# A change to a kernel

A Trainium2 kernel in Tile for eight cores. Each change is traced through the code before it is run; then its result is given, and at the end why.

## The inputs

From the reference program:

~~~python
kernel_name = 'mk_seq_preln_d1_jaxref_r4_40e712'
~~~

The reference program's inputs, by name, type and shape, before any split over the cores:

~~~text
L0_attn_x: bfloat16 [8, 512, 256]
L0_attn_ln1_w: bfloat16 [256]
L0_attn_ln1_b: bfloat16 [256]
L0_attn_q_w: bfloat16 [64, 256]
L0_attn_q_b: bfloat16 [64]
L0_attn_k_w: bfloat16 [64, 256]
L0_attn_k_b: bfloat16 [64]
L0_attn_v_w: bfloat16 [256, 256]
L0_attn_v_b: bfloat16 [256]
L0_attn_o_w: bfloat16 [256, 256]
L0_attn_o_b: bfloat16 [256]
L0_attn_ln2_w: bfloat16 [256]
L0_attn_ln2_b: bfloat16 [256]
L0_attn_f1_w: bfloat16 [1024, 256]
L0_attn_f1_b: bfloat16 [1024]
L0_attn_f2_w: bfloat16 [256, 1024]
L0_attn_f2_b: bfloat16 [256]
L0_ffn_W_fc: bfloat16 [1024, 256]
L0_ffn_ln_w: bfloat16 [1024]
L0_ffn_ln_b: bfloat16 [1024]
L0_ffn_W_proj: bfloat16 [256, 1024]
~~~

## The kernel

This version passes the check below. Lines that stand in the diff are not repeated here, as marked.

~~~python
import concourse.bass as bass
import concourse.tile as tile
from concourse import mybir
from concourse.masks import make_identity
FP = mybir.dt.float32
BF = mybir.dt.bfloat16
ACT = mybir.ActivationFunctionType
ALU = mybir.AluOpType
AX = mybir.AxisListType
PSUM = bass.MemoryType.PSUM
GROUP = [list(range(8))]
EPS = 1e-5
CORES = ("core_a", "core_b", "hbm")
def input_shard_spec():
    return {
        "L0_attn_x": (CORES, None, None),
        "L0_attn_f1_w": (CORES, None),
        "L0_attn_f1_b": (CORES,),
        "L0_attn_f2_w": (None, CORES),
        "L0_ffn_W_fc": (CORES, None),
        "L0_ffn_W_proj": (None, CORES),
        "L0_ffn_ln_w": (CORES,),
        "L0_ffn_ln_b": (CORES,),
    }
def kernel(tc, ins, outs):
    nc = tc.nc
    with (
        tc.tile_pool(name="const", bufs=1) as cp,
        tc.tile_pool(name="work", bufs=2) as wp,
        tc.tile_pool(name="ptr", bufs=2, space=PSUM) as ptr,
        tc.tile_pool(name="pmm", bufs=4, space=PSUM) as pmm,
# ... lines 32 to 97 stand in the diff
    w12f = cp.tile([128, 8, 257], FP, name="w12f")
    m2f = cp.tile([128, 260], FP, name="m2f")
    w34f = cp.tile([128, 8, 260], FP, name="w34f")
# ... lines 101 to 392 stand in the diff
~~~

## The check

Each version is built for the chip and then run in the instruction-level simulator with its race detector on. The run must end, and the outputs must be finite and agree with the reference within bounds. A version can fail by a data race, a semaphore race, a deadlock, NaN or inf, wrong values, a read of memory that it has not written, or a refusal by the build. The simulator fills memory that was never written with NaN and refuses most reads of bytes that still belong to an earlier tile. Tile gives a tile its slot at its first write; tiles of one tag take their slots in the order in which the code first writes them, while other ready work may be reordered; a deadlock over slots is found when the kernel is built.

## Change 1, to the kernel above

~~~diff
--- before.py
+++ after.py
@@ -32,66 +32,88 @@
         tc.tile_pool(name="psm", bufs=2, space=PSUM) as psm,
     ):
         body(tc, nc, ins, outs, cp, wp, ptr, pmm, psm)
+class InOrder:
+    def __init__(self, tc, eng):
+        self.tc, self.eng, self.last = tc, eng, None
+    def pin(self, ins):
+        if self.last is not None:
+            self.tc.add_manual_dep(
+                ins.ins, self.last.ins.name,
+                mybir.DependencyInfo(mybir.DependencyClass.NoSync, mybir.DependencyReason.DATA),
+                reason="keep_in_program_order",
+            )
+        self.last = ins
+        return ins
+    def __getattr__(self, name):
+        f = getattr(self.eng, name)
+        def call(*a, **k):
+            return self.pin(f(*a, **k))
+        return call
 def body(tc, nc, ins, outs, cp, wp, ptr, pmm, psm):
     out = outs[0]
     x = ins["L0_attn_x"]
     g = lambda n: ins["L0_attn_" + n]
-    V, S, G, T = nc.vector, nc.scalar, nc.gpsimd, nc.tensor
+    V, S, G, T, Y = (InOrder(tc, e) for e in (nc.vector, nc.scalar, nc.gpsimd, nc.tensor, nc.sync))
+    plan = []
+    def at(t, fn, *a):
+        plan.append((t, len(plan), fn, a))
     ident = cp.tile([128, 128], BF, name="ident")
-    make_identity(nc, ident[:])
+    G.memset(ident[:], 1.0)
+    G.affine_select(out=ident[:], in_=ident[:], compare_op=ALU.is_equal, fill=0.0, base=0,
+                    pattern=[[1, 128]], channel_multiplier=-1)
     nhalf = cp.tile([128, 4], FP, name="nhalf")
     V.memset(nhalf[:], -0.5)
     ones = cp.tile([128, 128], BF, name="ones")
     V.memset(ones[:], 1.0)
     onesf = cp.tile([128, 128], FP, name="onesf")
     V.memset(onesf[:], 1.0)
-    epsr = cp.tile([1, 1], FP, name="epsr")
-    V.memset(epsr[:], 1e-6)
     vt = cp.tile([128, 4, 257], BF, name="vt")
     V.memset(vt[:, :, 256:257], 1.0)
     xs = cp.tile([128, 4, 256], BF, name="xs")
     xsrc = x[0, :, :].rearrange("(c p) d -> p c d", p=128)
-    nc.sync.dma_start(xs[:, 0, :], xsrc[:, 0, :])
-    nc.sync.dma_start(xs[:, 1, :], xsrc[:, 1, :])
+    ow = cp.tile([128, 2, 256], BF, name="ow")
+    vw = cp.tile([128, 2, 256], BF, name="vw")
     qk = cp.tile([128, 256], BF, name="qk")
-    nc.sync.dma_start(qk[0:64, :], g("q_w")[:, :])
-    nc.sync.dma_start(qk[64:128, :], g("k_w")[:, :])
-    ow = cp.tile([128, 2, 256], BF, name="ow")
-    nc.sync.dma_start(ow[:], g("o_w")[:, :].rearrange("(k p) d -> p k d", p=128))
-    vw = cp.tile([128, 2, 256], BF, name="vw")
-    nc.sync.dma_start(vw[:], g("v_w")[:, :].rearrange("(k p) d -> p k d", p=128))
-    nc.sync.dma_start(xs[:, 2:4, :], xsrc[:, 2:4, :])
+    f1n = cp.tile([128, 256], BF, name="f1n")
+    f2n = cp.tile([128, 2, 128], BF, name="f2n")
     fpn = cp.tile([128, 2, 256], BF, name="fpn")
-    nc.sync.dma_start(fpn[:, 0, :], ins["L0_ffn_W_fc"][:, :])
-    nc.sync.dma_start(fpn[:, 1, :].rearrange("p (k h) -> p k h", k=2),
-                      ins["L0_ffn_W_proj"][:, :].rearrange("(k p) h -> p k h", p=128))
-    f1n = cp.tile([128, 256], BF, name="f1n")
-    nc.sync.dma_start(f1n[:], g("f1_w")[:, :])
-    f2n = cp.tile([128, 2, 128], BF, name="f2n")
-    nc.sync.dma_start(f2n[:], g("f2_w")[:, :].rearrange("(k p) h -> p k h", p=128))
     obr = cp.tile([128, 256], BF, name="obr")
-    nc.sync.dma_start(obr[:], g("o_b")[:].unsqueeze(0).to_broadcast([128, 256]))
-    va = cp.tile([128, 7], BF, name="va")
+    f2br = cp.tile([128, 256], BF, name="f2br")
+    va = cp.tile([128, 5], BF, name="va")
+    vo = cp.tile([128, 2], BF, name="vo")
+    vb = cp.tile([128, 7], BF, name="vb")
     def col(t, i, v, n, eng):
         eng.dma_start(t[:, i:i + n], v[:].rearrange("(k p) -> p k", k=n))
     with nc.allow_non_contiguous_dma(reason="vector columns"):
-        col(va, 0, g("ln1_w"), 2, nc.gpsimd)
-        col(va, 2, g("ln1_b"), 2, nc.gpsimd)
-        col(va, 4, g("v_b"), 2, nc.gpsimd)
-        nc.gpsimd.dma_start(va[0:64, 6:7], g("q_b")[:].unsqueeze(1))
-        nc.gpsimd.dma_start(va[64:128, 6:7], g("k_b")[:].unsqueeze(1))
-        vb = cp.tile([128, 7], BF, name="vb")
-        col(vb, 0, g("ln2_w"), 2, nc.sync)
-        col(vb, 2, g("ln2_b"), 2, nc.sync)
-        col(vb, 4, g("f1_b"), 1, nc.sync)
-        col(vb, 5, ins["L0_ffn_ln_w"], 1, nc.sync)
-        col(vb, 6, ins["L0_ffn_ln_b"], 1, nc.sync)
-    f2br = cp.tile([128, 256], BF, name="f2br")
-    nc.sync.dma_start(f2br[:], g("f2_b")[:].unsqueeze(0).to_broadcast([128, 256]))
+        Y.dma_start(xs[:, 0, :], xsrc[:, 0, :])
+        Y.dma_start(ow[:], g("o_w")[:, :].rearrange("(k p) d -> p k d", p=128))
+        Y.dma_start(qk[0:64, :], g("q_w")[:, :])
+        Y.dma_start(qk[64:128, :], g("k_w")[:, :])
+        Y.dma_start(vw[:], g("v_w")[:, :].rearrange("(k p) d -> p k d", p=128))
+        Y.dma_start(xs[:, 1, :], xsrc[:, 1, :])
+        Y.dma_start(xs[:, 2:4, :], xsrc[:, 2:4, :])
+        col(vo, 0, g("v_b"), 2, Y)
+        Y.dma_start(f1n[:], g("f1_w")[:, :])
+        Y.dma_start(f2n[:], g("f2_w")[:, :].rearrange("(k p) h -> p k h", p=128))
+        Y.dma_start(obr[:], g("o_b")[:].unsqueeze(0).to_broadcast([128, 256]))
+        col(vb, 0, g("ln2_w"), 2, Y)
+        col(vb, 2, g("ln2_b"), 2, Y)
+        col(vb, 4, g("f1_b"), 1, Y)
+        Y.dma_start(fpn[:, 0, :], ins["L0_ffn_W_fc"][:, :])
+        Y.dma_start(fpn[:, 1, :].rearrange("p (k h) -> p k h", k=2),
+                    ins["L0_ffn_W_proj"][:, :].rearrange("(k p) h -> p k h", p=128))
+        Y.dma_start(f2br[:], g("f2_b")[:].unsqueeze(0).to_broadcast([128, 256]))
+        col(vb, 5, ins["L0_ffn_ln_w"], 1, Y)
+        col(vb, 6, ins["L0_ffn_ln_b"], 1, Y)
+        col(va, 0, g("ln1_w"), 2, G)
+        col(va, 2, g("ln1_b"), 2, G)
+        G.dma_start(va[0:64, 4:5], g("q_b")[:].unsqueeze(1))
+        G.dma_start(va[64:128, 4:5], g("k_b")[:].unsqueeze(1))
     mask = cp.tile([128, 128], BF, name="mask")
-    G.memset(mask[:], 1.0)
-    G.affine_select(out=mask[:], in_=mask[:], compare_op=ALU.is_ge, fill=0.0, base=0,
-                    pattern=[[1, 128]], channel_multiplier=-1)
+    identf = cp.tile([128, 128], FP, name="identf")
+    def mk_mask():
+        G.affine_select(out=mask[:], in_=ones[:], compare_op=ALU.is_ge, fill=0.0, base=0,
+                        pattern=[[1, 128]], channel_multiplier=-1)
     gs = cp.tile([128, 2], FP, name="gs")
     gr = cp.tile([128, 8, 2], FP, name="gr")
     m1f = cp.tile([128, 257], FP, name="m1f")
@@ -101,292 +123,351 @@
     m1, w12, m2, w34 = (t[:].bitcast(BF) for t in (m1f, w12f, m2f, w34f))
     o = [cp.tile([128, 256], BF, name=f"o{c}") for c in range(4)]
     every = [cp.tile([128, 8, 256], BF, name=f"every{c}") for c in range(4)]
+    vaf = cp.tile([128, 6], FP, name="vaf")
+    vbf = cp.tile([128, 7], FP, name="vbf")
+    qkT = cp.tile([128, 2, 128], BF, name="qkT")
+    woT = cp.tile([128, 2, 256], BF, name="woT")
+    wvo = cp.tile([128, 2, 256], BF, name="wvo")
+    vbo = cp.tile([1, 256], BF, name="vbo")
+    def four(shape, dt, nm, n=4):
+        return [cp.tile(shape, dt, name=f"{nm}{c}") for c in range(n)]
+    xn = four([128, 256], BF, "xn")
+    y0 = four([128, 256], BF, "y0")
+    xf = four([128, 256], BF, "xf")
+    y1 = four([128, 256], FP, "y1")
+    res = four([128, 256], FP, "res")
+    hn = four([128, 256], BF, "hn")
+    x1 = four([128, 256], FP, "x1")
+    x1l = four([128, 256], FP, "x1l")
+    zn = four([128, 256], BF, "zn")
+    xnT = four([128, 2, 128], BF, "xnT")
+    hnT = four([128, 2, 256], BF, "hnT", 2)
+    znT = four([128, 2, 256], BF, "znT", 2)
+    phq = four([64, 128], BF, "phq")
+    phk = four([64, 128], BF, "phk")
+    g1 = four([128, 8, 256], BF, "g1", 2)
+    g2 = four([128, 8, 256], BF, "g2", 2)
+    g2s = four([128, 8, 256], BF, "g2s", 2)
+    mv0 = four([128, 2], FP, "mv0")
+    mv1 = four([128, 2], FP, "mv1")
+    mv2 = four([128, 2], FP, "mv2")
+    tt = four([128, 4], FP, "tt")
+    rs = four([128, 5], FP, "rs")
+    csr = cp.tile([128, 256], FP, name="csr")
+    lbr = cp.tile([128, 256], FP, name="lbr")
     with tc.collective(replica_groups=GROUP, sems=7,
                        shared_outs=[gr[:], w12f[:], w34f[:]] + [e[:] for e in every]) as cc:
         def bcast(i, dst, src):
             inc = cc.remote_dma_broadcast_einops(dst, src, remote_sem=cc.sems[i], repeat="R p f -> S p R f")
+            G.pin(cc.last_trigger)
             cc.wait_inc(cc.sems[i], inc, acquire=[dst])
-        def stats(src):
+        def power(c, i):
+            G.tensor_tensor(rs[c][:, i:i + 1], tt[c][:, i:i + 1], nhalf[:, 0:1], ALU.pow)
+        def stats(src, mv, c, i, m_=1.0, a_=EPS):
             st = wp.tile([128, 6], FP, name="st", bufs=4)
-            mv = wp.tile([128, 2], FP, name="mv", bufs=6)
             V.bn_stats(st[:], src)
             V.bn_aggr(mv[:], st[:])
-            return mv
-        def rstd(var, aff):
-            n = len(aff)
-            t = wp.tile([128, n], FP, name=f"rin{n}", bufs=4)
-            for i, (m_, a_) in enumerate(aff):
-                V.tensor_scalar(t[:, i:i + 1], var, m_, a_, ALU.mult, ALU.add)
-            r = wp.tile([128, n], FP, name=f"rs{n}", bufs=6)
-            G.tensor_tensor(r[:], t[:], nhalf[:, 0:n], ALU.pow)
-            return r
-        def transp(src, dst, copy):
+            V.tensor_scalar(tt[c][:, i:i + 1], mv[:, 1:2], m_, a_, ALU.mult, ALU.add)
+        def va_cast():
+            V.tensor_copy(vaf[:, 0:5], va[:])
+            V.tensor_scalar(vaf[:, 5:6], va[:, 4:5], 1.0, None, ALU.add)
+        def vb_cast():
+            V.tensor_copy(vbf[:], vb[:])
+        def tr2(src):
             p = ptr.tile([128, 2, 128], BF, name="p", tag="tr")
             for k in range(2):
-                T.transpose(p[:, k, :], src[:, k * 128:(k + 1) * 128], ident[:])
-            copy(dst, p[:])
-        vcopy = V.tensor_copy
-        scopy = S.copy
-        qkT = cp.tile([128, 2, 128], BF, name="qkT")
-        qkTw = cp.tile([128, 2, 128], BF, name="qkTw")
-        woT = cp.tile([128, 2, 256], BF, name="woT")
-        wvo = cp.tile([128, 2, 256], BF, name="wvo")
-        wvow = cp.tile([128, 2, 256], BF, name="wvow")
-        vbo = cp.tile([1, 256], BF, name="vbo")
-        vaf = cp.tile([128, 7], FP, name="vaf")
-        qkb = cp.tile([128, 2], FP, name="qkb")
-        def prep_qk():
-            p = ptr.tile([128, 2, 128], BF, name="p", tag="tr")
-            for k in range(2):
-                T.transpose(p[:, k, :], qk[:, k * 128:(k + 1) * 128], ident[:])
-            scopy(qkT[:], p[:])
-            vcopy(vaf[:], va[:])
-            for k in range(2):
-                V.tensor_scalar(qkTw[:, k, :], qkT[:, k, :], vaf[:, k:k + 1], None, ALU.mult)
-            pb = psm.tile([128, 1], FP, name="pb", tag="sm")
-            for k in range(2):
-                T.matmul(pb[:], qkT[:, k, :], va[:, 2 + k:3 + k], start=k == 0, stop=k == 1)
-            V.tensor_tensor(qkb[:, 0:1], pb[:], vaf[:, 6:7], ALU.add)
-            V.tensor_scalar(qkb[:, 1:2], qkb[:, 0:1], 1.0, None, ALU.add)
-        def prep_vo():
-            for k in range(2):
-                p = ptr.tile([128, 2, 128], BF, name="p", tag="tr")
-                for m in range(2):
-                    T.transpose(p[:, m, :], ow[:, m, k * 128:(k + 1) * 128], ident[:])
-                (scopy if k == 0 else vcopy)(woT[:, k, :].rearrange("p (m f) -> p m f", m=2), p[:])
-            pw = pmm.tile([128, 2, 256], FP, name="pw", tag="mm")
+                T.transpose(p[:, k, :], src(k), ident[:])
+            return p
+        st8 = {}
+        def wo_t(k):
+            st8["wo", k] = tr2(lambda m: ow[:, m, k * 128:(k + 1) * 128])
+        def wo_e(k):
+            (S.copy if k == 0 else V.tensor_copy)(woT[:, k, :].rearrange("p (m f) -> p m f", m=2), st8["wo", k][:])
+        def qk_t():
+            st8["qk"] = tr2(lambda k: qk[:, k * 128:(k + 1) * 128])
+        def qk_e():
+            S.copy(qkT[:], st8["qk"][:])
+        def wvo_m():
             for d in range(2):
+                p = st8["wvo", d] = pmm.tile([128, 256], FP, name="pw", tag="mm")
                 for k in range(2):
-                    T.matmul(pw[:, d, :], vw[:, k, d * 128:(d + 1) * 128], woT[:, k, :], start=k == 0, stop=k == 1)
-            scopy(wvo[:], pw[:])
-            for d in range(2):
-                V.tensor_scalar(wvow[:, d, :], wvo[:, d, :], vaf[:, d:d + 1], None, ALU.mult)
-            pb = psm.tile([1, 256], FP, name="pb", tag="sm")
-            for k in range(2):
-                T.matmul(pb[:], va[:, 4 + k:5 + k], woT[:, k, :], start=k == 0, stop=False)
-            for k in range(2):
-                T.matmul(pb[:], va[:, 2 + k:3 + k], wvo[:, k, :], start=False, stop=k == 1)
-            scopy(vbo[:], pb[:])
-        xn = cp.tile([128, 4, 256], BF, name="xn")
-        y0 = cp.tile([128, 4, 256], BF, name="y0")
-        xf = cp.tile([128, 4, 256], BF, name="xf")
-        y1 = cp.tile([128, 4, 256], FP, name="y1")
-        res = cp.tile([128, 4, 256], FP, name="res")
-        hn = cp.tile([128, 4, 256], BF, name="hn")
-        x1 = cp.tile([128, 4, 256], FP, name="x1")
-        zn = cp.tile([128, 4, 256], BF, name="zn")
-        xnT = [cp.tile([128, 2, 128], BF, name=f"xnT{c}") for c in range(4)]
-        hnT = [cp.tile([128, 2, 256], BF, name=f"hnT{c}") for c in range(2)]
-        znT = [cp.tile([128, 2, 256], BF, name=f"znT{c}") for c in range(2)]
-        phq = [cp.tile([64, 128], BF, name=f"phq{c}") for c in range(4)]
-        phk = [cp.tile([64, 128], BF, name=f"phk{c}") for c in range(4)]
-        g1 = [cp.tile([128, 8, 256], BF, name=f"g1{c}") for c in range(2)]
-        g2 = [cp.tile([128, 8, 256], BF, name=f"g2{c}") for c in range(2)]
-        g2s = [cp.tile([128, 8, 256], BF, name=f"g2s{c}") for c in range(2)]
-        def front_ln(c):
-            mv = stats(xs[:, c, :])
-            r = rstd(mv[:, 1:2], [(1.0, EPS), (1.0 + EPS, EPS * EPS)])
-            V.tensor_scalar(xn[:, c, :], xs[:, c, :], mv[:, 0:1], r[:, 1:2], ALU.subtract, ALU.mult)
-            V.tensor_scalar(y0[:, c, :], xs[:, c, :], mv[:, 0:1], r[:, 0:1], ALU.subtract, ALU.mult)
-        def front_t(c):
-            transp(xn[:, c, :], xnT[c][:], scopy)
-        def front_qk(c):
-            pq = pmm.tile([128, 128], FP, name="pq", tag="mm")
-            for k in range(2):
-                T.matmul(pq[:], qkTw[:, k, :], xnT[c][:, k, :], start=k == 0, stop=k == 1)
-            e = wp.tile([128, 128], BF, name="e")
-            S.activation(e[:], pq[:], ACT.Exp, bias=qkb[:, 0:1])
-            V.tensor_scalar(e[:], e[:], 1.0, None, ALU.min)
-            V.scalar_tensor_tensor(phq[c][:], pq[0:64, :], qkb[0:64, 1:2], e[0:64, :], ALU.add, ALU.max)
-            V.scalar_tensor_tensor(phk[c][:], pq[64:128, :], qkb[64:128, 1:2], e[64:128, :], ALU.add, ALU.max)
-        def front_v(c):
-            pv = pmm.tile([128, 256], FP, name="pv", tag="mm")
-            for k in range(2):
-                T.matmul(pv[:], xnT[c][:, k, :], wvow[:, k, :], start=k == 0, stop=False)
-            T.matmul(pv[:], ones[0:1, 0:128], vbo[:], start=False, stop=True)
-            scopy(vt[:, c, 0:256], pv[:])
-        def adds(c):
-            G.tensor_tensor(y0[:, c, :], y0[:, c, :], obr[:], ALU.add)
-            G.tensor_tensor(xf[:, c, :], xs[:, c, :], f2br[:], ALU.add)
-        def attn(c):
-            ps = pmm.tile([128, 4, 128], FP, name="ps", tag="mm")
-            sc = wp.tile([128, 4, 128], BF, name="sc")
-            for j in range(c + 1):
+                    T.matmul(p[:], vw[:, k, d * 128:(d + 1) * 128], woT[:, k, :], start=k == 0, stop=k == 1)
+        def wvo_e():
+            S.copy(wvo[:, 0, :], st8["wvo", 0][:])
+            V.tensor_copy(wvo[:, 1, :], st8["wvo", 1][:])
+        def vbo_m():
+            pb = st8["vbo"] = psm.tile([1, 256], FP, name="pb", tag="sm")
+            for k in range(2):
+                T.matmul(pb[:], vo[:, k:k + 1], woT[:, k, :], start=k == 0, stop=k == 1)
+        def vbo_e():
+            S.copy(vbo[:], st8["vbo"][:])
+        def ln0(c):
+            stats(xs[:, c, :], mv0[c], c, 0, 1.0 + EPS, EPS * EPS)
+            V.tensor_scalar(tt[c][:, 1:2], mv0[c][:, 1:2], EPS, None, ALU.add)
+        def xn_(c):
+            V.tensor_scalar(xn[c][:], xs[:, c, :], mv0[c][:, 0:1], rs[c][:, 0:1], ALU.subtract, ALU.mult)
+        def y0_(c):
+            V.tensor_scalar(rs[c][:, 4:5], mv0[c][:, 0:1], rs[c][:, 1:2], -1.0, ALU.mult, ALU.mult)
+            S.activation(y0[c][:], xs[:, c, :], ACT.Identity, bias=rs[c][:, 4:5], scale=rs[c][:, 1:2])
+        def y0_add(c):
+            G.tensor_tensor(y0[c][:], y0[c][:], obr[:], ALU.add)
+        def xf_add(c):
+            G.tensor_tensor(xf[c][:], xs[:, c, :], f2br[:], ALU.add)
+        def xn_t(c):
+            st8["xn", c] = tr2(lambda k: xn[c][:, k * 128:(k + 1) * 128])
+        def xn_e(c):
+            p = st8["xn", c]
+            V.tensor_scalar(xnT[c][:, 0, :], p[:, 0, :], vaf[:, 0:1], vaf[:, 2:3], ALU.mult, ALU.add)
+            S.activation(xnT[c][:, 1, :], p[:, 1, :], ACT.Identity, bias=vaf[:, 3:4], scale=vaf[:, 1:2])
+        def qk_m(c):
+            pq = st8["pq", c] = pmm.tile([128, 128], FP, name="pq", tag="mm")
+            for k in range(2):
+                T.matmul(pq[:], qkT[:, k, :], xnT[c][:, k, :], start=k == 0, stop=k == 1)
+        def exp_(c):
+            pq = st8["pq", c]
+            e = st8["e", c] = wp.tile([128, 128], BF, name="e")
+            S.activation(e[:], pq[:], ACT.Exp, bias=vaf[:, 4:5])
+            z = st8["z", c] = wp.tile([128, 128], BF, name="z")
+            S.activation(z[:], pq[:], ACT.Identity, bias=vaf[:, 5:6])
+        def phi_(c):
+            e, z = st8["e", c], st8["z", c]
+            V.scalar_tensor_tensor(phq[c][:], e[0:64, :], 1.0, z[0:64, :], ALU.min, ALU.max)
+            V.scalar_tensor_tensor(phk[c][:], e[64:128, :], 1.0, z[64:128, :], ALU.min, ALU.max)
+        def v_m(c):
+            p = st8["pv", c] = pmm.tile([128, 256], FP, name="pv", tag="mm")
+            for k in range(2):
+                T.matmul(p[:], xnT[c][:, k, :], wvo[:, k, :], start=k == 0, stop=False)
+            T.matmul(p[:], ones[0:1, 0:128], vbo[:], start=False, stop=True)
+        def v_e(c):
+            S.copy(vt[:, c, 0:256], st8["pv", c][:])
+        def sc_m(c):
+            ps = st8["ps", c] = pmm.tile([128, 4, 128], FP, name="ps", tag="mm")
+            for j in range(c, -1, -1):
                 T.matmul(ps[:, j, :], phk[j][:], phq[c][:], start=True, stop=True)
+        def sc_e(c):
+            ps = st8["ps", c]
+            sc = st8["sc", c] = wp.tile([128, 4, 128], BF, name="sc")
             V.tensor_tensor(sc[:, c, :], ps[:, c, :], mask[:], ALU.mult)
             if c:
-                scopy(sc[:, 0:c, :], ps[:, 0:c, :])
-            pa = pmm.tile([128, 257], FP, name="pa", tag="mm")
+                S.copy(sc[:, 0:c, :], ps[:, 0:c, :])
+        def av_m(c):
+            sc = st8["sc", c]
+            pa = st8["pa", c] = pmm.tile([128, 257], FP, name="pa", tag="mm")
             for j in range(c + 1):
                 T.matmul(pa[:], sc[:, j, :], vt[:, j, :], start=j == 0, stop=j == c)
-            den = wp.tile([128, 1], FP, name="den")
-            V.tensor_scalar(den[:], pa[:, 256:257], 1e-6, None, ALU.add)
-            rd = wp.tile([128, 1], FP, name="rd")
-            V.reciprocal(rd[:], den[:])
-            V.scalar_tensor_tensor(y1[:, c, :], pa[:, 0:256], rd[:], y0[:, c, :], ALU.mult, ALU.add)
+        def y1_(c):
+            pa = st8["pa", c]
+            d = wp.tile([128, 2], FP, name="den")
+            V.tensor_scalar(d[:, 0:1], pa[:, 256:257], 1e-6, None, ALU.add)
+            V.reciprocal(d[:, 1:2], d[:, 0:1])
+            V.scalar_tensor_tensor(y1[c][:], pa[:, 0:256], d[:, 1:2], y0[c][:], ALU.mult, ALU.add)
         def ln2(c):
-            mv = stats(y1[:, c, :])
-            r = rstd(mv[:, 1:2], [(1.0, EPS)])
-            G.tensor_tensor(res[:, c, :], xf[:, c, :], y1[:, c, :], ALU.add)
-            V.tensor_scalar(hn[:, c, :], y1[:, c, :], mv[:, 0:1], r[:, 0:1], ALU.subtract, ALU.mult)
-            transp(hn[:, c, :], hnT[c // 2][:, :, (c % 2) * 128:(c % 2 + 1) * 128], scopy)
-        vbf = cp.tile([128, 7], FP, name="vbf")
-        def gamma_send():
-            V.tensor_reduce(gs[:], fpn[:], axis=AX.X, op=ALU.add, apply_absolute_value=True)
-            bcast(0, gr[:], gs[:])
-        def prep_f12():
-            vcopy(vbf[:], vb[:])
-            p = ptr.tile([128, 2, 128], BF, name="p", tag="tr")
-            for k in range(2):
-                T.transpose(p[:, k, :], f1n[:, k * 128:(k + 1) * 128], ident[:])
-            f1u = wp.tile([128, 2, 128], BF, name="f1u")
-            scopy(f1u[:], p[:])
-            for k in range(2):
-                V.tensor_scalar(m1[:, k * 128:(k + 1) * 128], f1u[:, k, :], vbf[:, k:k + 1], None, ALU.mult)
+            stats(y1[c][:], mv1[c], c, 2)
+        def res_(c):
+            G.tensor_tensor(res[c][:], xf[c][:], y1[c][:], ALU.add)
+        def hn_(c):
+            V.tensor_scalar(hn[c][:], y1[c][:], mv1[c][:, 0:1], rs[c][:, 2:3], ALU.subtract, ALU.mult)
+        def hn_t(c):
+            st8["hn", c] = tr2(lambda k: hn[c][:, k * 128:(k + 1) * 128])
+        def hn_e(c):
+            S.copy(hnT[c // 2][:, :, (c % 2) * 128:(c % 2 + 1) * 128], st8["hn", c][:])
+        def f1_t():
+            st8["f1"] = tr2(lambda k: f1n[:, k * 128:(k + 1) * 128])
+        def f1_e():
+            u = st8["f1u"] = wp.tile([128, 2, 128], BF, name="f1u")
+            S.copy(u[:], st8["f1"][:])
+        def f1_s():
+            for k in range(2):
+                V.tensor_scalar(m1[:, k * 128:(k + 1) * 128], st8["f1u"][:, k, :], vbf[:, k:k + 1], None, ALU.mult)
+        def f1_b():
             pb = psm.tile([128, 1], FP, name="pb", tag="sm")
             for k in range(2):
-                T.matmul(pb[:], f1u[:, k, :], vb[:, 2 + k:3 + k], start=k == 0, stop=k == 1)
+                T.matmul(pb[:], st8["f1u"][:, k, :], vb[:, 2 + k:3 + k], start=k == 0, stop=k == 1)
             V.tensor_tensor(m1f[:, 256:257], pb[:], vbf[:, 4:5], ALU.add)
-            p = ptr.tile([128, 2, 128], BF, name="p", tag="tr")
-            for m in range(2):
-                T.transpose(p[:, m, :], f2n[:, m, :], ident[:])
-            scopy(m1[:, 256:512].rearrange("p (m f) -> p m f", m=2), p[:])
-            bcast(1, w12f[:], m1f[:])
-        def prep_q():
-            gt = wp.tile([128, 2], FP, name="gt")
+        def f2_t():
+            st8["f2"] = tr2(lambda m: f2n[:, m, :])
+        def f2_e():
+            S.copy(m1[:, 256:512].rearrange("p (m f) -> p m f", m=2), st8["f2"][:])
+        def gamma_sum():
+            for i in range(2):
+                j = wp.tile([128, 256], BF, name="junk")
+                S.activation(j[:], fpn[:, i, :], ACT.Abs, accum_out=gs[:, i:i + 1])
+        def q_g():
+            gt = st8["gt"] = wp.tile([128, 2], FP, name="gt")
             V.tensor_reduce(gt[:], gr[:].rearrange("p r a -> p a r"), axis=AX.X, op=ALU.add)
-            pg = psm.tile([128, 2], FP, name="pg", tag="sm")
+            pg = st8["pg"] = psm.tile([128, 2], FP, name="pg", tag="sm")
             T.matmul(pg[:], onesf[:], gt[:], start=True, stop=True)
+        def q_q():
+            pg = st8["pg"]
             th = wp.tile([128, 2, 2], FP, name="th")
             n = 0.5 / (1024 * 256)
             V.tensor_scalar(th[:, 0, :], pg[:], n, 0.5e-6, ALU.mult, ALU.add)
             V.tensor_scalar(th[:, 1, :], pg[:], -n, -0.5e-6, ALU.mult, ALU.add)
             a = wp.tile([128, 2, 256], BF, name="a")
-            q = wp.tile([128, 2, 256], BF, name="q")
+            q = st8["q"] = wp.tile([128, 2, 256], BF, name="q")
             for i in range(2):
                 V.tensor_scalar(a[:, i, :], fpn[:, i, :], th[:, 1, i:i + 1], None, ALU.is_lt)
                 V.scalar_tensor_tensor(q[:, i, :], fpn[:, i, :], th[:, 0, i:i + 1], a[:, i, :], ALU.is_gt, ALU.subtract)
-            p = ptr.tile([128, 2, 128], BF, name="p", tag="tr")
-            for k in range(2):
-                T.transpose(p[:, k, :], q[:, 0, k * 128:(k + 1) * 128], ident[:])
-            scopy(m2[:, 0:256].rearrange("p (m f) -> p m f", m=2), p[:])
-            p = ptr.tile([128, 2, 128], BF, name="p", tag="tr")
-            for m in range(2):
-                T.transpose(p[:, m, :], q[:, 1, m * 128:(m + 1) * 128], ident[:])
-            pu = wp.tile([128, 2, 128], BF, name="pu")
-            scopy(pu[:], p[:])
+        def q_t():
+            q = st8["q"]
+            st8["q0"] = tr2(lambda k: q[:, 0, k * 128:(k + 1) * 128])
+            st8["q1"] = tr2(lambda k: q[:, 1, k * 128:(k + 1) * 128])
+        def q_e():
+            S.copy(m2[:, 0:256].rearrange("p (m f) -> p m f", m=2), st8["q0"][:])
+            pu = st8["pu"] = wp.tile([128, 2, 128], BF, name="pu")
+            V.tensor_copy(pu[:], st8["q1"][:])
             V.tensor_scalar(m2[:, 256:512].rearrange("p (m f) -> p m f", m=2), pu[:], vbf[:, 5:6], None, ALU.mult)
+        def q_c():
             pc = psm.tile([128, 2, 2], FP, name="pc", tag="sm")
             for m in range(2):
-                T.matmul(pc[:, m, :], pu[:, m, :], vb[:, 5:7], start=True, stop=True)
-            vcopy(m2f[:, 256:260], pc[:].rearrange("p a b -> p (a b)"))
-            bcast(2, w34f[:], m2f[:])
-        csr = cp.tile([128, 256], FP, name="csr")
-        lbr = cp.tile([128, 256], FP, name="lbr")
-        identf = cp.tile([128, 128], FP, name="identf")
-        vcopy(identf[:], ident[:])
-        def rows():
+                T.matmul(pc[:, m, :], st8["pu"][:, m, :], vb[:, 5:7], start=True, stop=True)
+            V.tensor_copy(m2f[:, 256:260], pc[:].rearrange("p a b -> p (a b)"))
+        def rows_m():
+            V.tensor_copy(identf[:], ident[:])
             ct = wp.tile([128, 4], FP, name="ct")
             V.tensor_reduce(ct[:], w34f[:, :, 256:260].rearrange("p r a -> p a r"), axis=AX.X, op=ALU.add)
-            pr = psm.tile([128, 2, 2, 128], FP, name="pr", tag="sm")
+            pr = st8["pr"] = psm.tile([128, 2, 2, 128], FP, name="pr", tag="sm")
             for t in range(2):
                 for m in range(2):
                     T.matmul(pr[:, t, m, :], ct[:, 2 * m + t:2 * m + t + 1].to_broadcast([128, 128]), identf[:],
                              start=True, stop=True)
-            vcopy(csr[:], pr[:, 0, :, :].rearrange("p a b -> p (a b)"))
-            vcopy(lbr[:], pr[:, 1, :, :].rearrange("p a b -> p (a b)"))
-        def ffn1_up(h):
-            for b in range(8):
-                p = pmm.tile([128, 256], FP, name="pf", tag="mm")
-                for k in range(2):
-                    T.matmul(p[:], w12[:, b, k * 128:(k + 1) * 128], hnT[h][:, k, :], start=k == 0, stop=k == 1)
-                S.activation(g1[h][:, b, :], p[:], ACT.Gelu, bias=w12f[:, b, 256:257])
-        def ffn1_down(c):
+        def rows_e():
+            S.copy(csr[:], st8["pr"][:, 0, :, :].rearrange("p a b -> p (a b)"))
+            S.copy(lbr[:], st8["pr"][:, 1, :, :].rearrange("p a b -> p (a b)"))
+        def f1_up(h, b):
+            p = pmm.tile([128, 256], FP, name="pf", tag="mm")
+            for k in range(2):
+                T.matmul(p[:], w12[:, b, k * 128:(k + 1) * 128], hnT[h][:, k, :], start=k == 0, stop=k == 1)
+            S.activation(g1[h][:, b, :], p[:], ACT.Gelu, bias=w12f[:, b, 256:257])
+        def f1_down(c):
             h, cs = c // 2, slice((c % 2) * 128, (c % 2 + 1) * 128)
-            p = pmm.tile([128, 256], FP, name="pf2", tag="mm")
+            p = st8["pd", c] = pmm.tile([128, 256], FP, name="pf2", tag="mm")
             for b in range(8):
                 T.matmul(p[:], g1[h][:, b, cs], w12[:, b, 256:512], start=b == 0, stop=b == 7)
-            V.tensor_tensor(x1[:, c, :], p[:], res[:, c, :], ALU.add)
-            mv = stats(x1[:, c, :])
-            r = rstd(mv[:, 1:2], [(1.0, EPS)])
-            V.tensor_scalar(zn[:, c, :], x1[:, c, :], mv[:, 0:1], r[:, 0:1], ALU.subtract, ALU.mult)
-            transp(zn[:, c, :], znT[h][:, :, cs], vcopy)
-        def addlb(c):
-            G.tensor_tensor(x1[:, c, :], x1[:, c, :], lbr[:], ALU.add)
-        def ffn2_up(h):
-            for b in range(0, 8, 2):
-                p = pmm.tile([128, 2, 256], FP, name="pg", tag="mm")
-                for bb in range(2):
-                    for k in range(2):
-                        T.matmul(p[:, bb, :], w34[:, b + bb, k * 128:(k + 1) * 128], znT[h][:, k, :], start=k == 0, stop=k == 1)
-                S.activation(g2[h][:, b:b + 2, :], p[:], ACT.Gelu)
-                V.tensor_tensor(g2s[h][:, b:b + 2, :], g2[h][:, b:b + 2, :], g2[h][:, b:b + 2, :], ALU.mult)
-        def ffn2_down(c):
+        def x1_(c):
+            V.tensor_tensor(x1[c][:], st8["pd", c][:], res[c][:], ALU.add)
+            stats(x1[c][:], mv2[c], c, 3)
+        def zn_(c):
+            V.tensor_scalar(zn[c][:], x1[c][:], mv2[c][:, 0:1], rs[c][:, 3:4], ALU.subtract, ALU.mult)
+        def zn_t(c):
+            st8["zn", c] = tr2(lambda k: zn[c][:, k * 128:(k + 1) * 128])
+        def zn_e(c):
+            V.tensor_copy(znT[c // 2][:, :, (c % 2) * 128:(c % 2 + 1) * 128], st8["zn", c][:])
+        def lb_add(c):
+            G.tensor_tensor(x1l[c][:], x1[c][:], lbr[:], ALU.add)
+        def f2_up(h, b):
+            p = pmm.tile([128, 2, 256], FP, name="pg", tag="mm")
+            for bb in range(2):
+                for k in range(2):
+                    T.matmul(p[:, bb, :], w34[:, b + bb, k * 128:(k + 1) * 128], znT[h][:, k, :], start=k == 0, stop=k == 1)
+            S.activation(g2[h][:, b:b + 2, :], p[:], ACT.Gelu)
+        def sq(h, b):
+            V.tensor_tensor(g2s[h][:, b:b + 2, :], g2[h][:, b:b + 2, :], g2[h][:, b:b + 2, :], ALU.mult)
+        def f2_down(c):
             h, cs = c // 2, slice((c % 2) * 128, (c % 2 + 1) * 128)
-            psq = psm.tile([128, 2], FP, name="psq", tag="sm")
+            psq = st8["psq", c] = psm.tile([128, 2], FP, name="psq", tag="sm")
             for b in range(8):
                 T.matmul(psq[:, 0:1], g2[h][:, b, cs], ones[:, 0:1], start=b == 0, stop=b == 7)
             for b in range(8):
                 T.matmul(psq[:, 1:2], g2s[h][:, b, cs], ones[:, 0:1], start=b == 0, stop=b == 7)
-            p = pmm.tile([128, 256], FP, name="pp", tag="mm")
+            p = st8["pp", c] = pmm.tile([128, 256], FP, name="pp", tag="mm")
             for b in range(8):
                 T.matmul(p[:], g2[h][:, b, cs], w34[:, b, 256:512], start=b == 0, stop=b == 7)
-            mu = wp.tile([128, 1], FP, name="mu")
-            V.tensor_scalar(mu[:], psq[:, 0:1], -1.0 / 1024, None, ALU.mult)
-            q2 = wp.tile([128, 3], FP, name="q2")
-            V.tensor_tensor(q2[:, 0:1], mu[:], mu[:], ALU.mult)
+        def var_(c):
+            psq = st8["psq", c]
+            q2 = st8["q2", c] = wp.tile([128, 4], FP, name="q2")
+            V.tensor_scalar(q2[:, 3:4], psq[:, 0:1], -1.0 / 1024, None, ALU.mult)
+            V.tensor_tensor(q2[:, 0:1], q2[:, 3:4], q2[:, 3:4], ALU.mult)
             V.scalar_tensor_tensor(q2[:, 1:2], psq[:, 1:2], 1.0 / 1024, q2[:, 0:1], ALU.mult, ALU.subtract)
             V.tensor_scalar(q2[:, 2:3], q2[:, 1:2], 0.0, EPS, ALU.max, ALU.add)
-            rr = wp.tile([128, 1], FP, name="rr")
+            rr = st8["rr", c] = wp.tile([128, 1], FP, name="rr")
             G.tensor_tensor(rr[:], q2[:, 2:3], nhalf[:, 0:1], ALU.pow)
+        def o_(c):
             t = wp.tile([128, 256], FP, name="t")
-            V.scalar_tensor_tensor(t[:], csr[:], mu[:], p[:], ALU.mult, ALU.add)
-            V.scalar_tensor_tensor(o[c][:], t[:], rr[:], x1[:, c, :], ALU.mult, ALU.add)
+            V.scalar_tensor_tensor(t[:], csr[:], st8["q2", c][:, 3:4], st8["pp", c][:], ALU.mult, ALU.add)
+            V.scalar_tensor_tensor(o[c][:], t[:], st8["rr", c][:], x1l[c][:], ALU.mult, ALU.add)
+        def send(c):
             bcast(3 + c, every[c][:], o[c][:])
-            nc.sync.dma_start(out[:, c * 128:(c + 1) * 128, :].rearrange("r p d -> p r d"), every[c][:])
-        front_ln(0)
-        prep_qk()
-        front_ln(1)
-        front_t(0)
-        front_qk(0)
-        prep_vo()
-        front_t(1)
-        front_qk(1)
-        front_v(0)
-        adds(0)
-        attn(0)
-        front_ln(2)
-        front_v(1)
-        gamma_send()
-        adds(1)
-        attn(1)
-        front_ln(3)
-        front_t(2)
-        front_qk(2)
-        ln2(0)
-        prep_f12()
-        front_v(2)
-        adds(2)
-        front_t(3)
-        front_qk(3)
-        ln2(1)
-        attn(2)
-        front_v(3)
-        adds(3)
-        prep_q()
-        ln2(2)
-        attn(3)
-        ln2(3)
-        ffn1_up(0)
-        ffn1_up(1)
-        ffn1_down(0)
-        ffn1_down(1)
-        rows()
-        ffn1_down(2)
-        ffn1_down(3)
+            Y.dma_start(out[:, c * 128:(c + 1) * 128, :].rearrange("r p d -> p r d"), every[c][:])
+        at(2.7, wo_t, 0)
+        at(2.75, wo_t, 1)
+        at(3.0, wo_e, 0)
+        at(3.0, wo_e, 1)
+        at(3.3, wvo_m)
+        at(3.0, va_cast)
+        at(3.55, qk_t)
+        at(3.8, qk_e)
+        at(4.0, vbo_m)
+        at(4.25, wvo_e)
+        at(4.3, vbo_e)
+        at(2.9, mk_mask)
+        LAG = 1.2
         for c in range(4):
-            addlb(c)
-        ffn2_up(0)
-        ffn2_up(1)
+            u = LAG * c
+            at(2.2 + u, ln0, c)
+            at(2.8 + u, power, c, 0)
+            at(3.4 + u, power, c, 1)
+            at(3.4 + u, xn_, c)
+            at(3.8 + u, xn_t, c)
+            at(4.2 + u, xn_e, c)
+            at(4.6 + u, qk_m, c)
+            at(4.8 + u, v_m, c)
+            at(4.95 + u, exp_, c)
+            at(5.3 + u, v_e, c)
+            at(5.35 + u, phi_, c)
+            at(5.4 + u, y0_, c)
+            at(5.7 + u, y0_add, c)
+            at(5.75 + u, sc_m, c)
+            at(6.0 + u, sc_e, c)
+            at(6.4 + u, av_m, c)
+            at(6.8 + u, y1_, c)
+            at(7.4 + u, ln2, c)
+            at(7.5 + u, xf_add, c)
+            at(8.0 + u, power, c, 2)
+            at(8.1 + u, res_, c)
+            at(8.6 + u, hn_, c)
+            at(9.0 + u, hn_t, c)
+            at(9.3 + u, hn_e, c)
+        at(5.6, f1_t)
+        at(5.65, f2_t)
+        at(5.9, f1_e)
+        at(6.1, f2_e)
+        at(6.2, vb_cast)
+        at(6.3, f1_s)
+        at(6.4, f1_b)
+        at(6.7, bcast, 1, w12f[:], m1f[:])
+        at(6.9, gamma_sum)
+        at(7.8, bcast, 0, gr[:], gs[:])
+        at(12.0, q_g)
+        at(12.4, q_q)
+        at(13.6, q_t)
+        at(13.9, q_e)
+        at(14.3, q_c)
+        at(14.8, bcast, 2, w34f[:], m2f[:])
+        for b in range(8):
+            at(11.0 + 0.35 * b, f1_up, 0, b)
+            at(14.0 + 0.35 * b, f1_up, 1, b)
         for c in range(4):
-            ffn2_down(c)
+            u = (c % 2) * 1.1 + (c // 2) * 2.6
+            at(16.8 + u, f1_down, c)
+            at(17.9 + u, x1_, c)
+            at(18.7 + u, power, c, 3)
+            at(19.3 + u, zn_, c)
+            at(19.8 + u, zn_t, c)
+            at(20.1 + u, zn_e, c)
+        at(19.85, rows_m)
+        at(20.2, rows_e)
+        for c in range(4):
+            at(21.0 + c, lb_add, c)
+        for h in range(2):
+            for b in range(0, 8, 2):
+                at(21.5 + 0.3 * b + 2.2 * h, f2_up, h, b)
+                at(22.0 + 0.3 * b + 2.2 * h, sq, h, b)
+        for c in range(4):
+            u = 1.5 * c
+            at(26.5 + u, f2_down, c)
+            at(27.7 + u, var_, c)
+            at(28.2 + u, o_, c)
+            at(29.0 + u, send, c)
+        for _, _, fn, a in sorted(plan, key=lambda e: e[:2]):
+            fn(*a)
~~~

### Trace

1. The diff, hunk by hunk.
- `InOrder` wraps V, S, G, T and Y, and chains each engine's instructions by NoSync edges in the order of their calls.
- `plan`/`at` collect calls. They run in order of `sorted(plan, key=lambda e: e[:2])`, that is, by time and then by insertion.
- `ident` and `mask` are built with `affine_select`. `va` shrinks to 5 columns, `vo` holds `v_b`, and the loads are reordered on Y.
- `xn`, `y0`, `xf`, `y1`, `res`, `hn`, `x1` and `zn` become per-chunk tiles. `x1l`, `tt`, `rs` and `mv0..2` are new.
- ln1's affine moves from the weights to `xnT`.
- `gamma_sum` uses ScalarE accumulators. `bcast` pins its trigger on G.
- PSUM tags `tr` (2), `mm` (4) and `sm` (2) keep their slots, but most of their users are now split into produce and evacuate steps.

2. Are the masks right? For `ident`, the pattern `[[1,128]]` with multiplier -1 gives j-p, so `is_equal` keeps the diagonal and fills 0. For `mask`, `is_ge` keeps j>=p, reading `ones`, which was memset earlier. Both are as needed.

3. Does the moved affine compute the same function? `xn_e` gives `xn*vaf[:,k]+vaf[:,2+k]`. `qk_m` then uses the unscaled `qkT`, and `Exp` takes bias `vaf[:,4:5]`. `z` takes `vaf[:,5:6]`, which is that bias plus 1. `phi_` is max(min(e,1),z), the former formula. `vbo` drops its ln1_b term because `xnT` now carries it. Both SBUF inputs of `phk` start at partition 64, so they share a quadrant.

4. LayerNorm columns: `ln0` writes tt 0 with (1+EPS, EPS*EPS) and tt 1 with var+EPS, as the two removed affine pairs did. `y0_` computes x*r - mean*r through `rs[:,4:5]`. `ln2` uses column 2 and `x1_` uses column 3, matching `hn_` and `zn_`.

5. Can the pinned engine orders deadlock over PSUM slots?
- Tag `tr`: wo0 at 2.7 and wo1 at 2.75 are both evacuated at 3.0. qk is live 3.55 to 3.8. xn0 is live 3.8 to 4.2, and `qk_e` was inserted before `xn_t` at the tie. xn1 is live 5.0 to 5.4, f1 5.6 to 5.9, f2 5.65 to 6.1, xn2 6.2 to 6.6. q0 and q1 at 13.6 are freed at 13.9, and the last zn is live 23.5 to 23.8. At most two are live.
- Tag `mm`: the two wvo tiles are live 3.3 to 4.25. For each chunk pq is 4.6 to 4.95, pv 4.8 to 5.3, ps 5.75 to 6.0 and pa 6.4 to 6.8, repeated every 1.2, so at most three overlap. `f1_up` and `f2_up` evacuate within their own call. `f1_down` tiles are live 1.1 and `pp` tiles 1.7, with starts at least 1.1 apart, so these stay within four.
- Tag `sm`: vbo 4.0 to 4.3, pg 12.0 to 12.4, pr 19.85 to 20.2, and psq 1.2 long every 1.5. Two slots suffice.
Every release precedes the next need in call order, so no slot cycle appears.

6. Work-pool tags: `e` and `z` live 0.4, `sc` 0.4, `q2` and `rr` 0.5 from creation to last reader, against two slots and periods of 1.2 or 1.5. `st` and `den` are consumed inside one call. No conflict.

7. PSUM groups: `psq` has its two columns in one bank, accumulated one after the other. The Trainium skill's PSUM page says `first_mm` clears bits, not data, over the bank, so the finished column 0 keeps its value.

8. Since dependencies follow call order, does each plan entry read only what earlier entries wrote? Front end, c=0: ln0 2.2, power 2.8, xn_ 3.4, xn_t 3.8, xn_e 4.2, qk_m 4.6, v_m 4.8 (`wvo_e` 4.25, `vbo_e` 4.3). For c=3, u=3.6, and hn_e is at 12.9. `f1_up(0,0)` at 11.0 needs `hn_e(1)` at 10.5. `f1_up(1,0)` at 14.0 needs `hn_e(3)` at 12.9. Those hold.

9. FFN2 half 0: `zn_e(0)` is at 20.1 and `zn_e(1)` at 21.2. `f2_up(0,0)` is at 21.5, after both.

10. FFN2 half 1: `u = (c % 2) * 1.1 + (c // 2) * 2.6` gives u=2.6 for c=2 and u=3.7 for c=3. So `zn_e(2)` is at 22.7 and `zn_e(3)` at 20.1+3.7 = 23.8. `f2_up(1,0)` is at 21.5+0+2.2 = 23.7. It therefore runs before `zn_e(3)`. Its matmul reads `znT[h][:, k, :]`, all 256 columns of `znT[1]`, while `zn_e(2)` has filled only columns 0:128. Columns 128:256 are written by `V.tensor_copy(znT[c // 2][:, :, ...])` one entry later.

11. Could Tile reverse that order? No: the later write is recorded as write-after-read behind the matmul, so it waits for it. `znT1` is its own tile in the bufs=1 `const` pool, and no other printed write fills these columns. The half-written tile already has its slot, so the build has no missing allocation to object to. The columns hold the NaN fill.

12. Propagation: the b=0 group fills `p[:, 0:2, 128:256]` with NaN, and Gelu writes that to `g2[1][:, 0:2, 128:256]`. `f2_down(3)` reads exactly these columns, so `psq`, `pp` and `o[3]` become NaN and are broadcast. `f2_up(1,2)` at 24.3 comes after 23.8 and is clean.

13. Remaining tail: `lb_add(3)` at 24 follows `x1_(3)` at 21.6. `sq(1,6)` at 26.0 precedes `f2_down(0)` at 26.5. `rows_e` at 20.2 precedes `lb_add(0)`. These are sound.

14. Forecast: no build refusal, race or slot cycle shows in the printed lines. The misplaced `f2_up(1,0)` is certain on every schedule. The cause is a read of unwritten SBUF columns, and it should show itself as NaN in PSUM and in chunk 3 of the output. A report of the unwritten read itself is the nearest alternative.

Verdict before the run: it produces NaN or inf (chance of passing: 4 in 100).

### Result

The version read memory that it had not written, or went out of bounds.

~~~text
concourse.bass_interp.WorkerFailure: Worker process crashed during simulation: 1 (exit code 1), 2 (exit code 1), 4 (exit code 1), 5 (exit code 1)
Worker 1 raised RuntimeError: Attempt to read data for sbuf tensor znT1_220 (id: 88) accessed memory that's partially uninitialized
(The other workers' errors are in this exception's `raised`, and on stderr.)
~~~

## Trying a fix

Step 10 found this: the "partially uninitialized" `znT1_220` in worker 1's message is `znT1`, read by `f2_up(1,0)` at 23.7 before `zn_e(3)` at 23.8. Half 1 must start later; an offset of 2.4 puts it at 23.9, with `sq` shifted alike.

~~~diff
--- before.py
+++ after.py
@@ -462,6 +462,6 @@
         for h in range(2):
             for b in range(0, 8, 2):
-                at(21.5 + 0.3 * b + 2.2 * h, f2_up, h, b)
-                at(22.0 + 0.3 * b + 2.2 * h, sq, h, b)
+                at(21.5 + 0.3 * b + 2.4 * h, f2_up, h, b)
+                at(22.0 + 0.3 * b + 2.4 * h, sq, h, b)
         for c in range(4):
             u = 1.5 * c
~~~

`f2_up(1,0)` at 23.9 now follows `zn_e(3)` at 23.8, so all 256 columns of `znT1` are written first. The last `sq` moves to 26.2, still before `f2_down(0)` at 26.5, and no PSUM tile lives longer. The remaining risk is a fault in the tail that the crash hid, such as a race around the four final broadcasts or a value bound; none shows in the printed lines. Chance of passing: 88 in 100.

The patched version passed the check.

The run confirms that the reordered plan passes; the patched version was not run on a chip. The patch cures the fault, since both halves of `znT[1]` are written before any read. It gives up nothing of the change, only the early place of `f2_up(1, 0)`. The margin is 0.1. The `sq` line was not needed: at its old 24.2, `sq(1, 0)` would still follow 23.9. No run tested it alone. No other place needs mending.

## Why change 1 failed

The deciding rule comes from the check: a matmul's read of SBUF that was never written is refused, and half of a tile counts. A writer traced after its reader becomes a write-after-read and cannot come earlier. Before the change, every `ffn1_down` call, with its `transp` into `znT`, stood ahead of `ffn2_up(0)` in the code.

A chip would be harmed (not run): the b=0 group would multiply whatever those SBUF columns held, and chunk 3 would come out wrong.

The trace in hindsight. The cause was right, but the first symptom was not. Step 10 decided it. Step 14 is right about the misplaced call, but its symptom is false, and so is the verdict of NaN or inf: "it should show itself as NaN in PSUM and in chunk 3 of the output". The simulator refused the matmul's operand first, so nothing of that read reached PSUM; step 14 named that report only as "the nearest alternative". Step 12's propagation was therefore never reached and stays not run. The times in steps 5, 6, 8, 9, 10 and 13 recount correctly. The build's acceptance in step 11 is settled: workers reached simulation. The trace named no second fault, and the patched version's pass showed none.

To carry over. When calls are sorted by hand-set times, compute for each reader the time of the last writer of every slice it reads, including the last chunk of the last half. An unwritten matmul operand is refused at the read, before any NaN spreads.
